# A change to a kernel

A Trainium2 kernel in raw Bass for eight cores. Each change is traced through the code before it is run; then its result is given, and at the end why.

## The reference

~~~python
import numpy as np
import jax
import jax.numpy as jnp
def _softmax(x, axis=-1):
    return jax.nn.softmax(x, axis=axis)
def _gelu(x):
    return jax.nn.gelu(x, approximate=True)
def _silu(x):
    return jax.nn.silu(x)
def _sigmoid(x):
    return jax.nn.sigmoid(x)
def _layernorm(x, axis=-1, eps=1e-5):
    m = jnp.mean(x, axis=axis, keepdims=True)
    v = jnp.var(x, axis=axis, keepdims=True)
    return (x - m) / jnp.sqrt(v + eps)
def _scatter_add(tgt, idx, src, axis=0):
    return tgt.at[idx].add(src)
def _segment_sum(src, seg, n):
    return jax.ops.segment_sum(src, seg, n)
kernel_name = 'mk_seq_preln_d1_jaxref_4096_51372c'
def setup_inputs(seed: int = 0):
    np.random.seed(seed)
    _w = jnp.asarray
    def _L0_attn_setup():
        import jax, jax.numpy as jnp
        import numpy as np
        B, C, L = (64, 512, 4096)
        key = jax.random.key(seed)
        x = jax.random.normal(key, (B, C, L), dtype=jnp.float32)
        return {'x': x}
    _L0_attn_in = _L0_attn_setup()
    def _L0_ffn_setup():
        import jax, jax.numpy as jnp
        import numpy as np
        B, S, DIN, DOUT = (4, 2048, 4096, 4096)
        key = jax.random.key(seed)
        k1, k2, k3 = jax.random.split(key, 3)
        x = jax.random.normal(k1, (B, S, DIN), dtype=jnp.float32)
        bound_w = 1.0 / np.sqrt(DIN)
        weight = jax.random.uniform(k2, (DOUT, DIN), minval=-bound_w, maxval=bound_w, dtype=jnp.float32)
        bias = jax.random.uniform(k3, (DOUT,), minval=-bound_w, maxval=bound_w, dtype=jnp.float32)
        kk = jnp.asarray(1.0, dtype=jnp.float32)
        aa = jnp.asarray(1.0, dtype=jnp.float32)
        return {'x': x, 'weight': weight, 'bias': bias, 'kk': kk, 'aa': aa}
    _L0_ffn_in = _L0_ffn_setup()
    _d = {
        "L0_attn_x": _L0_attn_in["x"],
        "L0_ffn_weight": _L0_ffn_in["weight"],
        "L0_ffn_bias": _L0_ffn_in["bias"],
        "L0_ffn_kk": _L0_ffn_in["kk"],
        "L0_ffn_aa": _L0_ffn_in["aa"],
    }
    _x0 = _d["L0_attn_x"]
    _d["L0_attn_x"] = jax.random.normal(jax.random.fold_in(jax.random.key(seed), 1), (1, 8192, 4096), dtype=_x0.dtype)
    del _x0
    return _d
def reference(L0_attn_x, L0_ffn_weight, L0_ffn_bias, L0_ffn_kk, L0_ffn_aa):
    def _L0_attn_ref(x):
        import jax, jax.numpy as jnp
        import numpy as np
        B, C, L = (64, 512, 4096)
        b, c, l = x.shape
        q = jnp.transpose(x, (2, 0, 1))
        scale = jnp.asarray(c, x.dtype) ** 0.5
        scores = jnp.einsum('lnc,lmc->lnm', q, q) / scale
        prob = jax.nn.softmax(scores, axis=-1)
        msg = jnp.einsum('lnm,lmc->lnc', prob, q)
        return x + jnp.transpose(msg, (1, 2, 0))
    def _L0_ffn_ref(x, weight, bias, kk, aa):
        import jax, jax.numpy as jnp
        import numpy as np
        B, S, DIN, DOUT = (4, 2048, 4096, 4096)
        w_b = aa * jnp.tanh(kk * weight)
        y = jnp.einsum('bsi,oi->bso', x, w_b)
        return y + bias
    x = L0_attn_x
    x = x + _L0_attn_ref(_layernorm(x, axis=-1))
    x = x + _L0_ffn_ref(_layernorm(x, axis=-1), L0_ffn_weight, L0_ffn_bias, L0_ffn_kk, L0_ffn_aa)
    return x
~~~

## The kernel

This version passes the check below.

~~~python
import contextlib
import numpy as np
import ml_dtypes
import concourse.bass as bass
import concourse.mybir as mybir
from concourse.bass_utils import run_bass_kernel_spmd
F32 = mybir.dt.float32
BF16 = mybir.dt.bfloat16
AF = mybir.ActivationFunctionType
ALU = mybir.AluOpType
EPS = 1e-5
NCORES = 8
D = 4096
TOK = 1024
NT = TOK // 128
NOT_ = D // 512
IC = D // 128
NW = 16
WPC = (IC * 512) // NW
NWS = 5
NTO = 16
_NC_CACHE = {}
def build_nc():
    nc = bass.Bass("TRN2", target_bir_lowering=False)
    x_h = nc.dram_tensor("x", [TOK, D], F32, kind="ExternalInput")
    w_h = nc.dram_tensor("w2d", [NOT_ * 128, IC * 512], F32, kind="ExternalInput")
    br_h = nc.dram_tensor("biasrow", [1, D], F32, kind="ExternalInput")
    kk_h = nc.dram_tensor("kk", [128, 1], F32, kind="ExternalInput")
    aa_h = nc.dram_tensor("aa", [128, 1], F32, kind="ExternalInput")
    id_h = nc.dram_tensor("ident", [128, 128], BF16, kind="ExternalInput")
    y_h = nc.dram_tensor("y", [TOK, D], F32, kind="ExternalOutput")
    es = contextlib.ExitStack()
    sb = nc.sbuf_tensor
    h2T = es.enter_context(sb("h2T", [128, NT * D], BF16))
    wp = [es.enter_context(sb(f"wp{i}", [128, IC * 512], BF16)) for i in range(2)]
    xs = [es.enter_context(sb(f"xs{i}", [128, D], F32)) for i in range(2)]
    h2b = es.enter_context(sb("h2b", [128, D], BF16))
    wr = es.enter_context(sb("wring", [128, NWS * WPC], F32))
    kk = es.enter_context(sb("kk_sb", [128, 1], F32))
    aa = es.enter_context(sb("aa_sb", [128, 1], F32))
    ident = es.enter_context(sb("ident_sb", [128, 128], BF16))
    stats = es.enter_context(sb("stats", [128, 96], F32))
    mv = es.enter_context(sb("mv", [128, 2], F32))
    sc = es.enter_context(sb("sc", [128, 8], F32))
    s1a = es.enter_context(sb("s1a", [128, NT], F32))
    b1a = es.enter_context(sb("b1a", [128, NT], F32))
    rbb = [es.enter_context(sb(f"rb{i}", [128, 512], F32)) for i in range(4)]
    outs = [es.enter_context(sb(f"outs{i}", [128, 512], F32)) for i in range(4)]
    ps_acc = [es.enter_context(nc.psum_tensor(f"ps_acc{i}", [128, 512], F32)) for i in range(4)]
    ps_tr = [es.enter_context(nc.psum_tensor(f"ps_tr{i}", [128, 512], F32)) for i in range(2)]
    ps_wu = es.enter_context(nc.psum_tensor("ps_wu", [128, 512], F32))
    sem = nc.semaphore
    s_const = es.enter_context(sem("s_const"))
    s_xin = [es.enter_context(sem(f"s_xin{i}")) for i in range(2)]
    s_rb = [es.enter_context(sem(f"s_rb{i}")) for i in range(4)]
    s_ywr = [es.enter_context(sem(f"s_ywr{i}")) for i in range(4)]
    s_wl = [es.enter_context(sem(f"s_wl{i}")) for i in range(NWS)]
    s_ba = [es.enter_context(sem(f"s_ba{i}")) for i in range(4)]
    s_bb = [es.enter_context(sem(f"s_bb{i}")) for i in range(4)]
    s_v = es.enter_context(sem("s_v"))
    s_sc = es.enter_context(sem("s_sc"))
    s_evT = es.enter_context(sem("s_evT"))
    s_evTo = es.enter_context(sem("s_evTo"))
    s_trT = es.enter_context(sem("s_trT"))
    s_wp = es.enter_context(sem("s_wp"))
    s_grp = es.enter_context(sem("s_grp"))
    s_ev = es.enter_context(sem("s_ev"))
    block = es.enter_context(nc.Block())
    GROUPS = [(ot, t) for ot in range(NOT_) for t in range(NT)]
    NG = len(GROUPS)
    last_g_of_ot = {ot: max(g for g, (o, _) in enumerate(GROUPS) if o == ot)
                    for ot in range(NOT_)}
    evac_after_tile = {t: [] for t in range(NT)}
    late_evacs = []
    prev_tile = 0
    for g, (ot, t) in enumerate(GROUPS[:8]):
        at = max(t + 2, prev_tile)
        if at <= NT - 1:
            evac_after_tile[at].append(g)
            prev_tile = at
        else:
            late_evacs.append(g)
    late_evacs += [g for g in range(8, NG)]
    @block.sync
    def _(sync):
        sync.dma_start(kk[:, :], kk_h[:, :]).then_inc(s_const, 16)
        sync.dma_start(aa[:, :], aa_h[:, :]).then_inc(s_const, 16)
        sync.dma_start(ident[:, :], id_h[:, :]).then_inc(s_const, 16)
        sync.dma_start(xs[0][:, :], x_h[0:128, :]).then_inc(s_xin[0], 16)
        sync.dma_start(xs[1][:, :], x_h[128:256, :]).then_inc(s_xin[1], 16)
        def load_x(t):
            sync.wait_ge(s_sc, 3 * (t - 2) + 3)
            sync.wait_ge(s_v, 4 * (t - 2) + 4)
            sync.dma_start(xs[t % 2][:, :], x_h[t * 128:(t + 1) * 128, :]).then_inc(s_xin[t % 2], 16)
        def rb(g):
            ot, t = GROUPS[g]
            sync.dma_start(rbb[g % 4][:, :],
                           x_h[t * 128:(t + 1) * 128, ot * 512:(ot + 1) * 512]).then_inc(s_rb[g % 4], 16)
        def finish(og):
            oot, ott = GROUPS[og]
            sync.wait_ge(s_ba[og % 4], 16 * (og // 4 + 1))
            sync.dma_start(y_h[ott * 128:(ott + 1) * 128, oot * 512:(oot + 1) * 512],
                           outs[og % 4][:, :]).then_inc(s_ywr[og % 4], 16)
        for g in range(4):
            rb(g)
        load_x(2)
        load_x(3)
        for g in range(4, NG):
            if g <= 7:
                load_x(g)
            sync.wait_ge(s_ev, g - 3)
            finish(g - 4)
            rb(g)
            if g >= NG - 2:
                sync.wait_ge(s_ev, g - 1)
                finish(g - 2)
        for og in range(NG - 2, NG):
            sync.wait_ge(s_ev, og + 1)
            finish(og)
        for i in range(4):
            sync.wait_ge(s_ywr[i], 16 * (NG // 4))
    @block.vector
    def _(vector):
        def emit_evac(g):
            ot, t = GROUPS[g]
            vector.wait_ge(s_grp, g + 1)
            vector.wait_ge(s_rb[g % 4], 16 * (g // 4 + 1))
            if g >= 4:
                vector.wait_ge(s_ywr[g % 4], 16 * ((g - 4) // 4 + 1))
            vector.scalar_tensor_tensor(outs[g % 4][:, :], rbb[g % 4][:, :],
                                        s1a[:, t:t + 1], ps_acc[g % 4][:, :],
                                        ALU.mult, ALU.add)
            vector.drain()
            vector.tensor_scalar(outs[g % 4][:, :], outs[g % 4][:, :],
                                 b1a[:, t:t + 1], None, ALU.add).then_inc(s_ev, 1)
        vector.wait_ge(s_const, 48)
        for t in range(NT):
            p = t % 2
            vector.wait_ge(s_xin[p], 16 * (t // 2 + 1))
            for j in range(8):
                vector.bn_stats(stats[:, 48 * p + 6 * j:48 * p + 6 * j + 6],
                                xs[p][:, 512 * j:512 * (j + 1)])
            vector.drain()
            vector.bn_aggr(mv[:, 0:2], stats[:, 48 * p:48 * p + 48])
            vector.drain()
            vector.tensor_scalar(sc[:, 1:2], mv[:, 1:2], EPS, None, ALU.add).then_inc(s_v, 1)
            vector.wait_ge(s_sc, 3 * t + 1)
            vector.reciprocal(sc[:, 2:3], sc[:, 0:1])
            vector.drain()
            vector.tensor_scalar(s1a[:, t:t + 1], sc[:, 2:3], 2.0, 1.0, ALU.mult, ALU.add)
            vector.scalar_tensor_tensor(b1a[:, t:t + 1], mv[:, 0:1], -2.0, sc[:, 2:3],
                                        ALU.mult, ALU.mult)
            vector.drain()
            vector.tensor_scalar(sc[:, 3:4], mv[:, 1:2], s1a[:, t:t + 1], s1a[:, t:t + 1],
                                 ALU.mult, ALU.mult)
            vector.reciprocal(sc[:, 4:5], s1a[:, t:t + 1])
            vector.drain()
            vector.tensor_mul(sc[:, 2:3], sc[:, 2:3], sc[:, 4:5])
            vector.tensor_scalar(sc[:, 1:2], sc[:, 3:4], EPS, None, ALU.add)
            vector.drain()
            for _ in range(1):
                vector.tensor_scalar(sc[:, 3:4], sc[:, 2:3], sc[:, 2:3], sc[:, 1:2],
                                     ALU.mult, ALU.mult)
                vector.drain()
                vector.tensor_scalar(sc[:, 3:4], sc[:, 3:4], -0.5, 1.5, ALU.mult, ALU.add)
                vector.drain()
                vector.tensor_mul(sc[:, 2:3], sc[:, 2:3], sc[:, 3:4])
                vector.drain()
            vector.tensor_mul(sc[:, 3:4], sc[:, 2:3], aa[:, :])
            vector.drain()
            vector.tensor_mul(sc[:, 6:7], s1a[:, t:t + 1], sc[:, 3:4])
            vector.scalar_tensor_tensor(sc[:, 7:8], mv[:, 0:1], -1.0, s1a[:, t:t + 1],
                                        ALU.mult, ALU.mult)
            vector.drain()
            vector.tensor_mul(sc[:, 7:8], sc[:, 7:8], sc[:, 3:4]).then_inc(s_v, 1)
            vector.drain()
            vector.tensor_scalar(h2b[:, 0:1024], xs[p][:, 0:1024], sc[:, 6:7],
                                 sc[:, 7:8], ALU.mult, ALU.add).then_inc(s_v, 1)
            vector.tensor_scalar(h2b[:, 1024:2048], xs[p][:, 1024:2048], sc[:, 6:7],
                                 sc[:, 7:8], ALU.mult, ALU.add).then_inc(s_v, 1)
            for k in range(1, 8, 2):
                vector.wait_ge(s_trT, 8 * t + k + 1)
                vector.tensor_copy(h2T[:, t * D + k * 512: t * D + (k + 1) * 512],
                                   ps_tr[1][:, :]).then_inc(s_evTo, 1)
            for g in evac_after_tile[t]:
                emit_evac(g)
        for g in late_evacs:
            emit_evac(g)
    @block.scalar
    def _(scalar):
        wl = [0]
        def issue_w():
            w = wl[0]
            while w < NOT_ * NW and w % NWS >= 3:
                w += 1
            if w >= NOT_ * NW:
                return
            ot, j = divmod(w, NW)
            sl = w % NWS
            scalar.dma_start(wr[:, sl * WPC:(sl + 1) * WPC],
                             w_h[ot * 128:(ot + 1) * 128, j * WPC:(j + 1) * WPC]).then_inc(s_wl[sl], 16)
            wl[0] = w + 1
        def tanh_batch(ot, lo=0, hi=NTO):
            for jop in range(lo, hi):
                w = ot * NW + jop
                sl = w % NWS
                scalar.wait_ge(s_wl[sl], 16 * (w // NWS + 1))
                scalar.activation(wp[ot % 2][:, jop * WPC:(jop + 1) * WPC],
                                  wr[:, sl * WPC:(sl + 1) * WPC],
                                  AF.Tanh, bias=0.0, scale=kk[:, :]).then_inc(s_wp, 1)
                scalar.drain()
                if sl < 3:
                    issue_w()
        def tile_block(t):
            scalar.wait_ge(s_v, 4 * t + 1)
            scalar.activation(sc[:, 0:1], sc[:, 1:2], AF.Sqrt).then_inc(s_sc, 1)
            scalar.drain()
            scalar.wait_ge(s_v, 4 * t + 2)
            if t > 0:
                scalar.wait_ge(s_trT, 8 * t)
            scalar.activation(h2b[:, 2048:3072], xs[t % 2][:, 2048:3072], AF.Identity,
                              bias=sc[:, 7:8], scale=sc[:, 6:7]).then_inc(s_sc, 1)
            scalar.activation(h2b[:, 3072:D], xs[t % 2][:, 3072:D], AF.Identity,
                              bias=sc[:, 7:8], scale=sc[:, 6:7]).then_inc(s_sc, 1)
            for k in range(0, 8, 2):
                scalar.wait_ge(s_trT, 8 * t + k + 1)
                scalar.copy(h2T[:, t * D + k * 512: t * D + (k + 1) * 512],
                            ps_tr[0][:, :]).then_inc(s_evT, 1)
        scalar.wait_ge(s_const, 48)
        scalar.wait_ge(s_xin[0], 16)
        for _ in range(3):
            issue_w()
        tile_block(0)
        tanh_batch(0)
        for t in range(1, NT):
            tile_block(t)
            if 1 <= t <= 4:
                tanh_batch(1, 4 * (t - 1), 4 * t)
        for ot in range(2, NOT_):
            scalar.wait_ge(s_grp, last_g_of_ot[ot - 2] + 1)
            tanh_batch(ot)
    @block.tensor
    def _(tensor):
        tensor.wait_ge(s_const, 48)
        for _ in range(60):
            tensor.matmul(ps_wu[:, 0:128], ident[:, :], ident[:, :], start=True, stop=True)
        for j in range(NWS):
            tensor.wait_ge(s_wl[j], 16)
            for _ in range(3):
                tensor.matmul(ps_wu[:, 0:128], ident[:, :], ident[:, :], start=True, stop=True)
        trg_ctr = [0]
        def emit_tg(t):
            for k in range(8):
                if k == 0:
                    tensor.wait_ge(s_v, 4 * t + 3)
                elif k == 2:
                    tensor.wait_ge(s_v, 4 * t + 4)
                elif k == 4:
                    tensor.wait_ge(s_sc, 3 * t + 2)
                elif k == 6:
                    tensor.wait_ge(s_sc, 3 * t + 3)
                trg = trg_ctr[0]
                if trg >= 2:
                    u = trg - 2
                    tensor.wait_ge(s_evT if u % 2 == 0 else s_evTo, u // 2 + 1)
                for q in range(4):
                    ic = 4 * k + q
                    mm = tensor.matmul(ps_tr[trg % 2][:, q * 128:(q + 1) * 128],
                                       h2b[:, ic * 128:(ic + 1) * 128], ident[:, :],
                                       start=True, stop=True)
                mm.then_inc(s_trT, 1)
                trg_ctr[0] += 1
        emitted_t = set()
        for g, (ot, t) in enumerate(GROUPS):
            first_of_ot = (t <= 1)
            if t not in emitted_t:
                emit_tg(t)
                emitted_t.add(t)
            if not first_of_ot:
                tensor.wait_ge(s_wp, NTO * (ot + 1))
            if ot > 0:
                tensor.wait_ge(s_evT, 4 * (t + 1))
                tensor.wait_ge(s_evTo, 4 * (t + 1))
            if g >= 4:
                tensor.wait_ge(s_ev, g - 3)
            for ic in range(IC):
                if first_of_ot and ic % 8 == 0:
                    tensor.wait_ge(s_wp, NTO * ot + ic // 2 + 4)
                if ot == 0 and ic % 4 == 0:
                    k = ic // 4
                    tensor.wait_ge(s_evT if k % 2 == 0 else s_evTo,
                                   4 * t + k // 2 + 1)
                mm = tensor.matmul(ps_acc[g % 4][:, :],
                                   h2T[:, t * D + ic * 128: t * D + (ic + 1) * 128],
                                   wp[ot % 2][:, ic * 512:(ic + 1) * 512],
                                   start=(ic == 0), stop=(ic == IC - 1))
            mm.then_inc(s_grp, 1)
    @block.gpsimd
    def _(gpsimd):
        gpsimd.wait_ge(s_const, 48)
        gpsimd.wait_ge(s_xin[0], 16)
        def issue_piece(w):
            ot, j = divmod(w, NW)
            sl = w % NWS
            if w >= NWS:
                gpsimd.wait_ge(s_wp, w - NWS + 1)
            gpsimd.dma_start(wr[:, sl * WPC:(sl + 1) * WPC],
                             w_h[ot * 128:(ot + 1) * 128,
                                 j * WPC:(j + 1) * WPC]).then_inc(s_wl[sl], 16)
        def evens(ot):
            for j in range(NW):
                w = ot * NW + j
                if w % NWS >= 3:
                    issue_piece(w)
        evens(0)
        evens(1)
        for g in range(NG):
            ot = g // NT
            if g % NT == 0 and ot + 1 >= 2 and ot + 1 < NOT_:
                evens(ot + 1)
            oot, ott = GROUPS[g]
            gpsimd.wait_ge(s_ev, g + 1)
            gpsimd.dma_start(outs[g % 4][:, :],
                             bass.AP(br_h, oot * 512, [[0, 128], [1, 512]]),
                             accum_op=ALU.add).then_inc(s_ba[g % 4], 16)
    es.close()
    return nc
def kernel(L0_attn_x, L0_ffn_weight, L0_ffn_bias, L0_ffn_kk, L0_ffn_aa):
    x = np.asarray(L0_attn_x, np.float32).reshape(8192, D)
    W = np.asarray(L0_ffn_weight, np.float32)
    bias = np.asarray(L0_ffn_bias, np.float32)
    kk_v = np.float32(np.asarray(L0_ffn_kk))
    aa_v = np.float32(np.asarray(L0_ffn_aa))
    w2d = np.ascontiguousarray(
        W.T.reshape(IC, 128, NOT_, 512).transpose(2, 1, 0, 3).reshape(NOT_ * 128, IC * 512))
    biasrow = np.ascontiguousarray(bias.reshape(1, D))
    kk_b = np.full((128, 1), kk_v, np.float32)
    aa_b = np.full((128, 1), aa_v, np.float32)
    ident = np.eye(128, dtype=ml_dtypes.bfloat16)
    if "nc" not in _NC_CACHE:
        _NC_CACHE["nc"] = build_nc()
    nc = _NC_CACHE["nc"]
    in_maps = []
    for c in range(NCORES):
        in_maps.append({
            "x": x[c * TOK:(c + 1) * TOK, :],
            "w2d": w2d,
            "biasrow": biasrow,
            "kk": kk_b,
            "aa": aa_b,
            "ident": ident,
        })
    res = run_bass_kernel_spmd(nc, in_maps, core_ids=list(range(NCORES)))
    out = np.concatenate([np.asarray(r["y"]) for r in res.results], axis=0)
    return out.reshape(1, 8192, D).astype(np.float32, copy=False)
~~~

## The check

Each version is built for the chip and then run in the instruction-level simulator with its race detector on. The run must end, and the outputs must be finite and agree with the reference within bounds. A version can fail by a data race, a semaphore race, a deadlock, NaN or inf, wrong values, a read of memory that it has not written, or a refusal by the build. The simulator fills memory that was never written with NaN and refuses most reads of bytes that still belong to an earlier tile.

## Change 1, to the kernel above

~~~diff
--- before.py
+++ after.py
@@ -6,6 +6,7 @@
 from concourse.bass_utils import run_bass_kernel_spmd
 F32 = mybir.dt.float32
 BF16 = mybir.dt.bfloat16
+I32 = mybir.dt.int32
 AF = mybir.ActivationFunctionType
 ALU = mybir.AluOpType
 EPS = 1e-5
@@ -13,316 +14,350 @@
 D = 4096
 TOK = 1024
 NT = TOK // 128
-NOT_ = D // 512
-IC = D // 128
-NW = 16
-WPC = (IC * 512) // NW
-NWS = 5
-NTO = 16
+NO = D // 512
+PPB = 16
+PW = 1024
+NCH = 4
+CW = D // NCH
+RING = 4
+NBANK = 6
+NRB = 4
+RS_MAGIC = float(0x5F1FFFF9)
+RS_A = 2.38924456
+RS_C = 0.703952253
+RS_B = 3.0 / (RS_C * RS_C)
+RS_K = 0.5 * RS_C * RS_C * RS_C
 _NC_CACHE = {}
+ARRIVAL = [("x", 0), ("w", 1), ("x", 1), ("w", 3), ("x", 2), ("w", 3), ("x", 3), ("w", 3),
+           ("x", 4), ("w", 3), ("x", 5), ("w", 8), ("x", 6), ("w", 6), ("x", 7)]
+JOIN = [1, 4, 7, 10, 13, 16]
+EARLY = 5
+JOIN6 = 4
+JOIN7 = 9
+POOL_TILES = 6
+def tensor_order():
+    todo = []
+    joined = []
+    for p in range(PPB + 1):
+        for t, j in enumerate(JOIN):
+            if j == p:
+                todo.append(("T", t))
+                todo += [("U", t, 0, q) for q in range(p)]
+                joined.append(t)
+        if p < PPB:
+            todo += [("U", t, 0, p) for t in joined]
+    for p in range(PPB):
+        for t, j in ((6, JOIN6), (7, JOIN7)):
+            if j == p:
+                todo.append(("T", t))
+                todo += [("U", t, 0, q) for q in range(PPB)]
+        todo += [("U", t, 1, p) for t in range(EARLY)]
+    for ot in range(1, NO):
+        for t in range(EARLY if ot == 1 else 0, NT):
+            todo += [("U", t, ot, p) for p in range(PPB)]
+    return todo
 def build_nc():
     nc = bass.Bass("TRN2", target_bir_lowering=False)
     x_h = nc.dram_tensor("x", [TOK, D], F32, kind="ExternalInput")
-    w_h = nc.dram_tensor("w2d", [NOT_ * 128, IC * 512], F32, kind="ExternalInput")
+    w_h = nc.dram_tensor("wpieces", [NO * PPB * 128, PW], F32, kind="ExternalInput")
     br_h = nc.dram_tensor("biasrow", [1, D], F32, kind="ExternalInput")
     kk_h = nc.dram_tensor("kk", [128, 1], F32, kind="ExternalInput")
     aa_h = nc.dram_tensor("aa", [128, 1], F32, kind="ExternalInput")
     id_h = nc.dram_tensor("ident", [128, 128], BF16, kind="ExternalInput")
     y_h = nc.dram_tensor("y", [TOK, D], F32, kind="ExternalOutput")
     es = contextlib.ExitStack()
-    sb = nc.sbuf_tensor
-    h2T = es.enter_context(sb("h2T", [128, NT * D], BF16))
-    wp = [es.enter_context(sb(f"wp{i}", [128, IC * 512], BF16)) for i in range(2)]
-    xs = [es.enter_context(sb(f"xs{i}", [128, D], F32)) for i in range(2)]
-    h2b = es.enter_context(sb("h2b", [128, D], BF16))
-    wr = es.enter_context(sb("wring", [128, NWS * WPC], F32))
-    kk = es.enter_context(sb("kk_sb", [128, 1], F32))
-    aa = es.enter_context(sb("aa_sb", [128, 1], F32))
-    ident = es.enter_context(sb("ident_sb", [128, 128], BF16))
-    stats = es.enter_context(sb("stats", [128, 96], F32))
-    mv = es.enter_context(sb("mv", [128, 2], F32))
-    sc = es.enter_context(sb("sc", [128, 8], F32))
-    s1a = es.enter_context(sb("s1a", [128, NT], F32))
-    b1a = es.enter_context(sb("b1a", [128, NT], F32))
-    rbb = [es.enter_context(sb(f"rb{i}", [128, 512], F32)) for i in range(4)]
-    outs = [es.enter_context(sb(f"outs{i}", [128, 512], F32)) for i in range(4)]
-    ps_acc = [es.enter_context(nc.psum_tensor(f"ps_acc{i}", [128, 512], F32)) for i in range(4)]
-    ps_tr = [es.enter_context(nc.psum_tensor(f"ps_tr{i}", [128, 512], F32)) for i in range(2)]
-    ps_wu = es.enter_context(nc.psum_tensor("ps_wu", [128, 512], F32))
-    sem = nc.semaphore
-    s_const = es.enter_context(sem("s_const"))
-    s_xin = [es.enter_context(sem(f"s_xin{i}")) for i in range(2)]
-    s_rb = [es.enter_context(sem(f"s_rb{i}")) for i in range(4)]
-    s_ywr = [es.enter_context(sem(f"s_ywr{i}")) for i in range(4)]
-    s_wl = [es.enter_context(sem(f"s_wl{i}")) for i in range(NWS)]
-    s_ba = [es.enter_context(sem(f"s_ba{i}")) for i in range(4)]
-    s_bb = [es.enter_context(sem(f"s_bb{i}")) for i in range(4)]
-    s_v = es.enter_context(sem("s_v"))
-    s_sc = es.enter_context(sem("s_sc"))
-    s_evT = es.enter_context(sem("s_evT"))
-    s_evTo = es.enter_context(sem("s_evTo"))
-    s_trT = es.enter_context(sem("s_trT"))
-    s_wp = es.enter_context(sem("s_wp"))
-    s_grp = es.enter_context(sem("s_grp"))
-    s_ev = es.enter_context(sem("s_ev"))
+    def sb(name, shape, dt):
+        return es.enter_context(nc.sbuf_tensor(name, shape, dt))
+    h2T = sb("h2T", [128, NT * D], BF16)
+    wp = [sb(f"wp{i}", [128, PPB * PW], BF16) for i in range(2)]
+    xs = [sb(f"xs{i}", [128, D], F32) for i in range(2)]
+    h2b = sb("h2b", [128, D], BF16)
+    wr = [sb(f"wr{i}", [128, PW], F32) for i in range(RING)]
+    rb = [sb(f"rb{i}", [128, 512], F32) for i in range(NRB)]
+    outs = [sb(f"outs{i}", [128, 512], F32) for i in range(NRB)]
+    bb = [sb(f"bb{i}", [128, 512], F32) for i in range(2)]
+    kk = sb("kk_sb", [128, 1], F32)
+    aa = sb("aa_sb", [128, 1], F32)
+    aak = sb("aak", [128, 1], F32)
+    ident = sb("ident_sb", [128, 128], BF16)
+    stats = sb("stats", [128, 48], F32)
+    mv = sb("mv", [128, 2], F32)
+    sc = sb("sc", [128, 8], F32)
+    cf = [sb(f"cf{i}", [128, 2], F32) for i in range(2)]
+    s1a = sb("s1a", [128, NT], F32)
+    b1a = sb("b1a", [128, NT], F32)
+    acc = [es.enter_context(nc.psum_tensor(f"acc{i}", [128, 512], F32)) for i in range(NBANK)]
+    ptr = [es.enter_context(nc.psum_tensor(f"ptr{i}", [128, CW], BF16)) for i in range(2)]
+    def sem(name):
+        return es.enter_context(nc.semaphore(name))
+    s_const = sem("s_const")
+    s_x = [[sem(f"s_x{i}_{c}") for c in range(NCH)] for i in range(2)]
+    s_w = [sem(f"s_w{i}") for i in range(RING)]
+    s_rb = [sem(f"s_rb{i}") for i in range(NRB)]
+    s_bb = [sem(f"s_bb{i}") for i in range(2)]
+    s_y = [sem(f"s_y{i}") for i in range(NRB)]
+    s_cf = sem("s_cf")
+    s_nA = sem("s_nA")
+    s_nP = sem("s_nP")
+    s_tr = sem("s_tr")
+    s_eA = sem("s_eA")
+    s_eD = sem("s_eD")
+    s_wt = sem("s_wt")
+    s_grp = sem("s_grp")
+    s_ev = sem("s_ev")
+    todo = tensor_order()
+    opened, closed = [], []
+    for u in todo:
+        if u[0] == "U" and u[3] == 0:
+            opened.append((u[1], u[2]))
+        if u[0] == "U" and u[3] == PPB - 1:
+            closed.append((u[1], u[2]))
+    bank_of = {g: i % NBANK for i, g in enumerate(opened)}
+    nth = {g: i for i, g in enumerate(closed)}
+    bank_free = {g: nth[opened[i - NBANK]] + 1 for i, g in enumerate(opened) if i >= NBANK}
+    last_of = {ot: max(nth[g] for g in closed if g[1] == ot) for ot in range(NO)}
+    NG = len(closed)
+    def act_chunks(t):
+        return (0, 1) if t < POOL_TILES else (0, 1, 2, 3)
+    nA, nP = {}, {}
+    for t in range(NT):
+        for c in range(NCH):
+            if c in act_chunks(t):
+                nA[t, c] = len(nA) + 1
+            else:
+                nP[t, c] = len(nP) + 1
+    def wait_normalized(eng, t, c):
+        if (t, c) in nA:
+            eng.wait_ge(s_nA, nA[t, c])
+        else:
+            eng.wait_ge(s_nP, nP[t, c])
+    def wait_transposed(eng, t, c):
+        eng.wait_ge(s_eA if c % 2 == 0 else s_eD, 2 * t + c // 2 + 1)
     block = es.enter_context(nc.Block())
-    GROUPS = [(ot, t) for ot in range(NOT_) for t in range(NT)]
-    NG = len(GROUPS)
-    last_g_of_ot = {ot: max(g for g, (o, _) in enumerate(GROUPS) if o == ot)
-                    for ot in range(NOT_)}
-    evac_after_tile = {t: [] for t in range(NT)}
-    late_evacs = []
-    prev_tile = 0
-    for g, (ot, t) in enumerate(GROUPS[:8]):
-        at = max(t + 2, prev_tile)
-        if at <= NT - 1:
-            evac_after_tile[at].append(g)
-            prev_tile = at
-        else:
-            late_evacs.append(g)
-    late_evacs += [g for g in range(8, NG)]
     @block.sync
     def _(sync):
+        sync.dma_start(ident[:, :], id_h[:, :]).then_inc(s_const, 16)
         sync.dma_start(kk[:, :], kk_h[:, :]).then_inc(s_const, 16)
         sync.dma_start(aa[:, :], aa_h[:, :]).then_inc(s_const, 16)
-        sync.dma_start(ident[:, :], id_h[:, :]).then_inc(s_const, 16)
-        sync.dma_start(xs[0][:, :], x_h[0:128, :]).then_inc(s_xin[0], 16)
-        sync.dma_start(xs[1][:, :], x_h[128:256, :]).then_inc(s_xin[1], 16)
         def load_x(t):
-            sync.wait_ge(s_sc, 3 * (t - 2) + 3)
-            sync.wait_ge(s_v, 4 * (t - 2) + 4)
-            sync.dma_start(xs[t % 2][:, :], x_h[t * 128:(t + 1) * 128, :]).then_inc(s_xin[t % 2], 16)
-        def rb(g):
-            ot, t = GROUPS[g]
-            sync.dma_start(rbb[g % 4][:, :],
-                           x_h[t * 128:(t + 1) * 128, ot * 512:(ot + 1) * 512]).then_inc(s_rb[g % 4], 16)
-        def finish(og):
-            oot, ott = GROUPS[og]
-            sync.wait_ge(s_ba[og % 4], 16 * (og // 4 + 1))
-            sync.dma_start(y_h[ott * 128:(ott + 1) * 128, oot * 512:(oot + 1) * 512],
-                           outs[og % 4][:, :]).then_inc(s_ywr[og % 4], 16)
-        for g in range(4):
-            rb(g)
-        load_x(2)
-        load_x(3)
-        for g in range(4, NG):
-            if g <= 7:
-                load_x(g)
-            sync.wait_ge(s_ev, g - 3)
-            finish(g - 4)
-            rb(g)
-            if g >= NG - 2:
-                sync.wait_ge(s_ev, g - 1)
-                finish(g - 2)
-        for og in range(NG - 2, NG):
-            sync.wait_ge(s_ev, og + 1)
-            finish(og)
-        for i in range(4):
-            sync.wait_ge(s_ywr[i], 16 * (NG // 4))
+            for c in range(NCH):
+                if t >= 2:
+                    wait_normalized(sync, t - 2, c)
+                sync.dma_start(xs[t % 2][:, c * CW:(c + 1) * CW],
+                               x_h[t * 128:(t + 1) * 128, c * CW:(c + 1) * CW]).then_inc(s_x[t % 2][c], 16)
+        def load_w(w):
+            if w >= RING:
+                sync.wait_ge(s_wt, w - RING + 1)
+            sync.dma_start(wr[w % RING][:, :],
+                           w_h[w * 128:(w + 1) * 128, :]).then_inc(s_w[w % RING], 16)
+        w = 0
+        for kind, n in ARRIVAL:
+            if kind == "x":
+                load_x(n)
+            else:
+                for _ in range(n):
+                    load_w(w)
+                    w += 1
+        while w < NO * PPB:
+            load_w(w)
+            w += 1
+        for i in range(NG - NT, NG):
+            t, ot = closed[i]
+            sync.wait_ge(s_ev, i + 1)
+            sync.dma_start(y_h[t * 128:(t + 1) * 128, ot * 512:(ot + 1) * 512],
+                           outs[i % NRB][:, :]).then_inc(s_y[i % NRB], 16)
+        for i in range(NRB):
+            sync.wait_ge(s_y[i], 16 * (NG // NRB))
+    @block.gpsimd
+    def _(gpsimd):
+        def normalize(t):
+            gpsimd.wait_ge(s_cf, t + 1)
+            for c in (2, 3):
+                if t > 0:
+                    gpsimd.wait_ge(s_tr, 4 * (t - 1) + c + 1)
+                gpsimd.tensor_scalar(h2b[:, c * CW:(c + 1) * CW], xs[t % 2][:, c * CW:(c + 1) * CW],
+                                     cf[t % 2][:, 0:1], cf[t % 2][:, 1:2],
+                                     ALU.mult, ALU.add).then_inc(s_nP, 1)
+        def load_bias(ot):
+            if ot >= 2:
+                gpsimd.wait_ge(s_ev, last_of[ot - 2] + 1)
+            gpsimd.dma_start(bb[ot % 2][:, :],
+                             bass.AP(br_h, ot * 512, [[0, 128], [1, 512]])).then_inc(s_bb[ot % 2], 16)
+        def load_res(i):
+            t, ot = closed[i]
+            if i >= NRB:
+                gpsimd.wait_ge(s_ev, i - NRB + 1)
+            gpsimd.dma_start(rb[i % NRB][:, :],
+                             x_h[t * 128:(t + 1) * 128, ot * 512:(ot + 1) * 512]).then_inc(s_rb[i % NRB], 16)
+        for t in range(POOL_TILES):
+            normalize(t)
+        load_bias(0)
+        load_bias(1)
+        for i in range(NRB):
+            load_res(i)
+        for i in range(NG):
+            t, ot = closed[i]
+            gpsimd.wait_ge(s_ev, i + 1)
+            if i < NG - NT:
+                gpsimd.dma_start(y_h[t * 128:(t + 1) * 128, ot * 512:(ot + 1) * 512],
+                                 outs[i % NRB][:, :]).then_inc(s_y[i % NRB], 16)
+            if i + NRB < NG:
+                load_res(i + NRB)
+            for o in range(2, NO):
+                if last_of[o - 2] == i:
+                    load_bias(o)
     @block.vector
     def _(vector):
-        def emit_evac(g):
-            ot, t = GROUPS[g]
-            vector.wait_ge(s_grp, g + 1)
-            vector.wait_ge(s_rb[g % 4], 16 * (g // 4 + 1))
-            if g >= 4:
-                vector.wait_ge(s_ywr[g % 4], 16 * ((g - 4) // 4 + 1))
-            vector.scalar_tensor_tensor(outs[g % 4][:, :], rbb[g % 4][:, :],
-                                        s1a[:, t:t + 1], ps_acc[g % 4][:, :],
+        def rsqrt(v, y, tmp):
+            vector.tensor_scalar(y.bitcast(I32), v.bitcast(I32), -0.5, RS_MAGIC, ALU.mult, ALU.add)
+            vector.drain()
+            vector.tensor_scalar(tmp, y, y, v, ALU.mult, ALU.mult)
+            vector.drain()
+            vector.scalar_tensor_tensor(y, tmp, -RS_A, y, ALU.add, ALU.mult)
+            vector.drain()
+            vector.tensor_scalar(tmp, y, y, v, ALU.mult, ALU.mult)
+            vector.drain()
+            vector.scalar_tensor_tensor(y, tmp, -RS_B, y, ALU.add, ALU.mult)
+            vector.drain()
+        def coefficients(t):
+            p = t % 2
+            for c in range(NCH):
+                vector.wait_ge(s_x[p][c], 16 * (t // 2 + 1))
+                for j in range(2):
+                    k = 2 * c + j
+                    vector.bn_stats(stats[:, 6 * k:6 * k + 6], xs[p][:, 512 * k:512 * (k + 1)])
+            vector.drain()
+            vector.bn_aggr(mv[:, 0:2], stats[:, 0:48])
+            vector.drain()
+            mean, var = mv[:, 0:1], mv[:, 1:2]
+            v, y, tmp, s6 = sc[:, 0:1], sc[:, 1:2], sc[:, 2:3], sc[:, 3:4]
+            s1 = s1a[:, t:t + 1]
+            vector.tensor_scalar(v, var, EPS, None, ALU.add)
+            vector.drain()
+            rsqrt(v, y, tmp)
+            vector.tensor_scalar(s1, y, 2.0 * RS_K, 1.0, ALU.mult, ALU.add)
+            vector.tensor_scalar(b1a[:, t:t + 1], y, mean, -2.0 * RS_K, ALU.mult, ALU.mult)
+            vector.drain()
+            vector.tensor_scalar(tmp, var, s1, s1, ALU.mult, ALU.mult)
+            vector.drain()
+            vector.tensor_scalar(v, tmp, EPS, None, ALU.add)
+            vector.drain()
+            rsqrt(v, y, tmp)
+            if t >= 2:
+                for c in range(NCH):
+                    wait_normalized(vector, t - 2, c)
+            vector.tensor_scalar(cf[p][:, 0:1], y, s1, aak[:, :], ALU.mult, ALU.mult)
+            vector.drain()
+            vector.tensor_scalar(cf[p][:, 1:2], cf[p][:, 0:1], mean, -1.0,
+                                 ALU.mult, ALU.mult).then_inc(s_cf, 1)
+        def evict_transposed(t):
+            for c in (1, 3):
+                vector.wait_ge(s_tr, 4 * t + c + 1)
+                vector.tensor_copy(h2T[:, t * D + c * CW:t * D + (c + 1) * CW],
+                                   ptr[1][:, :]).then_inc(s_eD, 1)
+        def evict(i):
+            t, ot = closed[i]
+            r, o = rb[i % NRB], outs[i % NRB]
+            vector.wait_ge(s_rb[i % NRB], 16 * (i // NRB + 1))
+            vector.wait_ge(s_bb[ot % 2], 16 * (ot // 2 + 1))
+            vector.scalar_tensor_tensor(r[:, :], r[:, :], s1a[:, t:t + 1], bb[ot % 2][:, :],
                                         ALU.mult, ALU.add)
             vector.drain()
-            vector.tensor_scalar(outs[g % 4][:, :], outs[g % 4][:, :],
-                                 b1a[:, t:t + 1], None, ALU.add).then_inc(s_ev, 1)
+            if i >= NRB:
+                vector.wait_ge(s_y[i % NRB], 16 * (i // NRB))
+            vector.wait_ge(s_grp, i + 1)
+            vector.scalar_tensor_tensor(o[:, :], acc[bank_of[t, ot]][:, :], b1a[:, t:t + 1], r[:, :],
+                                        ALU.add, ALU.add).then_inc(s_ev, 1)
         vector.wait_ge(s_const, 48)
+        vector.tensor_scalar(aak[:, :], aa[:, :], RS_K, None, ALU.mult)
+        done = 0
         for t in range(NT):
-            p = t % 2
-            vector.wait_ge(s_xin[p], 16 * (t // 2 + 1))
-            for j in range(8):
-                vector.bn_stats(stats[:, 48 * p + 6 * j:48 * p + 6 * j + 6],
-                                xs[p][:, 512 * j:512 * (j + 1)])
-            vector.drain()
-            vector.bn_aggr(mv[:, 0:2], stats[:, 48 * p:48 * p + 48])
-            vector.drain()
-            vector.tensor_scalar(sc[:, 1:2], mv[:, 1:2], EPS, None, ALU.add).then_inc(s_v, 1)
-            vector.wait_ge(s_sc, 3 * t + 1)
-            vector.reciprocal(sc[:, 2:3], sc[:, 0:1])
-            vector.drain()
-            vector.tensor_scalar(s1a[:, t:t + 1], sc[:, 2:3], 2.0, 1.0, ALU.mult, ALU.add)
-            vector.scalar_tensor_tensor(b1a[:, t:t + 1], mv[:, 0:1], -2.0, sc[:, 2:3],
-                                        ALU.mult, ALU.mult)
-            vector.drain()
-            vector.tensor_scalar(sc[:, 3:4], mv[:, 1:2], s1a[:, t:t + 1], s1a[:, t:t + 1],
-                                 ALU.mult, ALU.mult)
-            vector.reciprocal(sc[:, 4:5], s1a[:, t:t + 1])
-            vector.drain()
-            vector.tensor_mul(sc[:, 2:3], sc[:, 2:3], sc[:, 4:5])
-            vector.tensor_scalar(sc[:, 1:2], sc[:, 3:4], EPS, None, ALU.add)
-            vector.drain()
-            for _ in range(1):
-                vector.tensor_scalar(sc[:, 3:4], sc[:, 2:3], sc[:, 2:3], sc[:, 1:2],
-                                     ALU.mult, ALU.mult)
-                vector.drain()
-                vector.tensor_scalar(sc[:, 3:4], sc[:, 3:4], -0.5, 1.5, ALU.mult, ALU.add)
-                vector.drain()
-                vector.tensor_mul(sc[:, 2:3], sc[:, 2:3], sc[:, 3:4])
-                vector.drain()
-            vector.tensor_mul(sc[:, 3:4], sc[:, 2:3], aa[:, :])
-            vector.drain()
-            vector.tensor_mul(sc[:, 6:7], s1a[:, t:t + 1], sc[:, 3:4])
-            vector.scalar_tensor_tensor(sc[:, 7:8], mv[:, 0:1], -1.0, s1a[:, t:t + 1],
-                                        ALU.mult, ALU.mult)
-            vector.drain()
-            vector.tensor_mul(sc[:, 7:8], sc[:, 7:8], sc[:, 3:4]).then_inc(s_v, 1)
-            vector.drain()
-            vector.tensor_scalar(h2b[:, 0:1024], xs[p][:, 0:1024], sc[:, 6:7],
-                                 sc[:, 7:8], ALU.mult, ALU.add).then_inc(s_v, 1)
-            vector.tensor_scalar(h2b[:, 1024:2048], xs[p][:, 1024:2048], sc[:, 6:7],
-                                 sc[:, 7:8], ALU.mult, ALU.add).then_inc(s_v, 1)
-            for k in range(1, 8, 2):
-                vector.wait_ge(s_trT, 8 * t + k + 1)
-                vector.tensor_copy(h2T[:, t * D + k * 512: t * D + (k + 1) * 512],
-                                   ps_tr[1][:, :]).then_inc(s_evTo, 1)
-            for g in evac_after_tile[t]:
-                emit_evac(g)
-        for g in late_evacs:
-            emit_evac(g)
+            coefficients(t)
+            evict_transposed(t)
+            if t >= 5:
+                upto = next((j for j, u in enumerate(todo) if u == ("T", t + 1)), len(todo))
+                n = sum(1 for u in todo[:upto] if u[0] == "U" and u[3] == PPB - 1) if t + 1 < NT else done
+                while done < n:
+                    evict(done)
+                    done += 1
+        while done < NG:
+            evict(done)
+            done += 1
     @block.scalar
     def _(scalar):
-        wl = [0]
-        def issue_w():
-            w = wl[0]
-            while w < NOT_ * NW and w % NWS >= 3:
-                w += 1
-            if w >= NOT_ * NW:
-                return
-            ot, j = divmod(w, NW)
-            sl = w % NWS
-            scalar.dma_start(wr[:, sl * WPC:(sl + 1) * WPC],
-                             w_h[ot * 128:(ot + 1) * 128, j * WPC:(j + 1) * WPC]).then_inc(s_wl[sl], 16)
-            wl[0] = w + 1
-        def tanh_batch(ot, lo=0, hi=NTO):
-            for jop in range(lo, hi):
-                w = ot * NW + jop
-                sl = w % NWS
-                scalar.wait_ge(s_wl[sl], 16 * (w // NWS + 1))
-                scalar.activation(wp[ot % 2][:, jop * WPC:(jop + 1) * WPC],
-                                  wr[:, sl * WPC:(sl + 1) * WPC],
-                                  AF.Tanh, bias=0.0, scale=kk[:, :]).then_inc(s_wp, 1)
-                scalar.drain()
-                if sl < 3:
-                    issue_w()
-        def tile_block(t):
-            scalar.wait_ge(s_v, 4 * t + 1)
-            scalar.activation(sc[:, 0:1], sc[:, 1:2], AF.Sqrt).then_inc(s_sc, 1)
-            scalar.drain()
-            scalar.wait_ge(s_v, 4 * t + 2)
-            if t > 0:
-                scalar.wait_ge(s_trT, 8 * t)
-            scalar.activation(h2b[:, 2048:3072], xs[t % 2][:, 2048:3072], AF.Identity,
-                              bias=sc[:, 7:8], scale=sc[:, 6:7]).then_inc(s_sc, 1)
-            scalar.activation(h2b[:, 3072:D], xs[t % 2][:, 3072:D], AF.Identity,
-                              bias=sc[:, 7:8], scale=sc[:, 6:7]).then_inc(s_sc, 1)
-            for k in range(0, 8, 2):
-                scalar.wait_ge(s_trT, 8 * t + k + 1)
-                scalar.copy(h2T[:, t * D + k * 512: t * D + (k + 1) * 512],
-                            ps_tr[0][:, :]).then_inc(s_evT, 1)
+        def tanh_piece(w):
+            ot, p = divmod(w, PPB)
+            if p == 0 and ot >= 2:
+                scalar.wait_ge(s_grp, last_of[ot - 2] + 1)
+            scalar.wait_ge(s_w[w % RING], 16 * (w // RING + 1))
+            scalar.activation(wp[ot % 2][:, p * PW:(p + 1) * PW], wr[w % RING][:, :],
+                              AF.Tanh, bias=0.0, scale=kk[:, :]).then_inc(s_wt, 1)
+        def normalize(t):
+            scalar.wait_ge(s_cf, t + 1)
+            for c in act_chunks(t):
+                if t > 0:
+                    scalar.wait_ge(s_tr, 4 * (t - 1) + c + 1)
+                scalar.activation(h2b[:, c * CW:(c + 1) * CW], xs[t % 2][:, c * CW:(c + 1) * CW],
+                                  AF.Identity, bias=cf[t % 2][:, 1:2],
+                                  scale=cf[t % 2][:, 0:1]).then_inc(s_nA, 1)
+        def evict_transposed(t):
+            for c in (0, 2):
+                scalar.wait_ge(s_tr, 4 * t + c + 1)
+                scalar.copy(h2T[:, t * D + c * CW:t * D + (c + 1) * CW],
+                            ptr[0][:, :]).then_inc(s_eA, 1)
         scalar.wait_ge(s_const, 48)
-        scalar.wait_ge(s_xin[0], 16)
-        for _ in range(3):
-            issue_w()
-        tile_block(0)
-        tanh_batch(0)
-        for t in range(1, NT):
-            tile_block(t)
-            if 1 <= t <= 4:
-                tanh_batch(1, 4 * (t - 1), 4 * t)
-        for ot in range(2, NOT_):
-            scalar.wait_ge(s_grp, last_g_of_ot[ot - 2] + 1)
-            tanh_batch(ot)
+        w = 0
+        tile = 0
+        for kind, n in ARRIVAL:
+            if kind == "w":
+                for _ in range(n):
+                    tanh_piece(w)
+                    w += 1
+                normalize(tile)
+                evict_transposed(tile)
+                tile += 1
+        normalize(tile)
+        evict_transposed(tile)
+        while w < NO * PPB:
+            tanh_piece(w)
+            w += 1
     @block.tensor
     def _(tensor):
         tensor.wait_ge(s_const, 48)
         for _ in range(60):
-            tensor.matmul(ps_wu[:, 0:128], ident[:, :], ident[:, :], start=True, stop=True)
-        for j in range(NWS):
-            tensor.wait_ge(s_wl[j], 16)
-            for _ in range(3):
-                tensor.matmul(ps_wu[:, 0:128], ident[:, :], ident[:, :], start=True, stop=True)
-        trg_ctr = [0]
-        def emit_tg(t):
-            for k in range(8):
-                if k == 0:
-                    tensor.wait_ge(s_v, 4 * t + 3)
-                elif k == 2:
-                    tensor.wait_ge(s_v, 4 * t + 4)
-                elif k == 4:
-                    tensor.wait_ge(s_sc, 3 * t + 2)
-                elif k == 6:
-                    tensor.wait_ge(s_sc, 3 * t + 3)
-                trg = trg_ctr[0]
-                if trg >= 2:
-                    u = trg - 2
-                    tensor.wait_ge(s_evT if u % 2 == 0 else s_evTo, u // 2 + 1)
-                for q in range(4):
-                    ic = 4 * k + q
-                    mm = tensor.matmul(ps_tr[trg % 2][:, q * 128:(q + 1) * 128],
-                                       h2b[:, ic * 128:(ic + 1) * 128], ident[:, :],
-                                       start=True, stop=True)
-                mm.then_inc(s_trT, 1)
-                trg_ctr[0] += 1
-        emitted_t = set()
-        for g, (ot, t) in enumerate(GROUPS):
-            first_of_ot = (t <= 1)
-            if t not in emitted_t:
-                emit_tg(t)
-                emitted_t.add(t)
-            if not first_of_ot:
-                tensor.wait_ge(s_wp, NTO * (ot + 1))
-            if ot > 0:
-                tensor.wait_ge(s_evT, 4 * (t + 1))
-                tensor.wait_ge(s_evTo, 4 * (t + 1))
-            if g >= 4:
-                tensor.wait_ge(s_ev, g - 3)
-            for ic in range(IC):
-                if first_of_ot and ic % 8 == 0:
-                    tensor.wait_ge(s_wp, NTO * ot + ic // 2 + 4)
-                if ot == 0 and ic % 4 == 0:
-                    k = ic // 4
-                    tensor.wait_ge(s_evT if k % 2 == 0 else s_evTo,
-                                   4 * t + k // 2 + 1)
-                mm = tensor.matmul(ps_acc[g % 4][:, :],
-                                   h2T[:, t * D + ic * 128: t * D + (ic + 1) * 128],
-                                   wp[ot % 2][:, ic * 512:(ic + 1) * 512],
-                                   start=(ic == 0), stop=(ic == IC - 1))
-            mm.then_inc(s_grp, 1)
-    @block.gpsimd
-    def _(gpsimd):
-        gpsimd.wait_ge(s_const, 48)
-        gpsimd.wait_ge(s_xin[0], 16)
-        def issue_piece(w):
-            ot, j = divmod(w, NW)
-            sl = w % NWS
-            if w >= NWS:
-                gpsimd.wait_ge(s_wp, w - NWS + 1)
-            gpsimd.dma_start(wr[:, sl * WPC:(sl + 1) * WPC],
-                             w_h[ot * 128:(ot + 1) * 128,
-                                 j * WPC:(j + 1) * WPC]).then_inc(s_wl[sl], 16)
-        def evens(ot):
-            for j in range(NW):
-                w = ot * NW + j
-                if w % NWS >= 3:
-                    issue_piece(w)
-        evens(0)
-        evens(1)
-        for g in range(NG):
-            ot = g // NT
-            if g % NT == 0 and ot + 1 >= 2 and ot + 1 < NOT_:
-                evens(ot + 1)
-            oot, ott = GROUPS[g]
-            gpsimd.wait_ge(s_ev, g + 1)
-            gpsimd.dma_start(outs[g % 4][:, :],
-                             bass.AP(br_h, oot * 512, [[0, 128], [1, 512]]),
-                             accum_op=ALU.add).then_inc(s_ba[g % 4], 16)
+            tensor.matmul(acc[0][:, 0:128], ident[:, :], ident[:, :], start=True, stop=True)
+        seen_w = 0
+        seen_t = set()
+        for u in todo:
+            if u[0] == "T":
+                t = u[1]
+                for c in range(NCH):
+                    wait_normalized(tensor, t, c)
+                    i = 4 * t + c
+                    if i >= 2:
+                        wait_transposed(tensor, (i - 2) // 4, (i - 2) % 4)
+                    for q in range(8):
+                        mm = tensor.transpose(ptr[i % 2][:, q * 128:(q + 1) * 128],
+                                              h2b[:, c * CW + q * 128:c * CW + (q + 1) * 128], ident[:, :])
+                    mm.then_inc(s_tr, 1)
+                continue
+            _, t, ot, p = u
+            if ot * PPB + p >= seen_w:
+                seen_w = ot * PPB + p + 1
+                tensor.wait_ge(s_wt, seen_w)
+            if (t, p // 4) not in seen_t:
+                seen_t.add((t, p // 4))
+                wait_transposed(tensor, t, p // 4)
+            if p == 0 and (t, ot) in bank_free:
+                tensor.wait_ge(s_ev, bank_free[t, ot])
+            for q in range(2):
+                k = 2 * p + q
+                mm = tensor.matmul(acc[bank_of[t, ot]][:, :],
+                                   h2T[:, t * D + k * 128:t * D + (k + 1) * 128],
+                                   wp[ot % 2][:, k * 512:(k + 1) * 512],
+                                   start=(k == 0), stop=(k == 2 * PPB - 1))
+            if p == PPB - 1:
+                mm.then_inc(s_grp, 1)
     es.close()
     return nc
 def kernel(L0_attn_x, L0_ffn_weight, L0_ffn_bias, L0_ffn_kk, L0_ffn_aa):
@@ -331,8 +366,8 @@
     bias = np.asarray(L0_ffn_bias, np.float32)
     kk_v = np.float32(np.asarray(L0_ffn_kk))
     aa_v = np.float32(np.asarray(L0_ffn_aa))
-    w2d = np.ascontiguousarray(
-        W.T.reshape(IC, 128, NOT_, 512).transpose(2, 1, 0, 3).reshape(NOT_ * 128, IC * 512))
+    wpieces = np.ascontiguousarray(
+        W.T.reshape(PPB, 2, 128, NO, 512).transpose(3, 0, 2, 1, 4).reshape(NO * PPB * 128, PW))
     biasrow = np.ascontiguousarray(bias.reshape(1, D))
     kk_b = np.full((128, 1), kk_v, np.float32)
     aa_b = np.full((128, 1), aa_v, np.float32)
@@ -344,7 +379,7 @@
     for c in range(NCORES):
         in_maps.append({
             "x": x[c * TOK:(c + 1) * TOK, :],
-            "w2d": w2d,
+            "wpieces": wpieces,
             "biasrow": biasrow,
             "kk": kk_b,
             "aa": aa_b,
~~~

### Trace

1. Hunks in order.
- I32 is added, along with new constants (RING 4, NBANK 6, NRB 4, RS_*), the ARRIVAL list and `tensor_order()`.
- Weights become `wpieces`, 128 pieces of [128, 1024].
- SBUF: `wring` becomes four `wr`; `bb`, `aak` and `cf` are new; `stats` shrinks.
- PSUM: six `acc` banks and two bf16 `ptr`; `ps_wu` is gone.
- Semaphores are new per chunk, ring slot and stage.
- Host-side tables appear: `opened`, `closed`, `bank_of`, `nth`, `bank_free`, `last_of`.
- All five engine bodies are rewritten, and the host weight layout changes.

2. Space. Large tensors: h2T 65536, wp 65536, xs 32768, h2b 8192, wr 16384, rb 8192, outs 8192, bb 4096, in all 208896 bytes. Small ones: 12 + 256 + 192 + 8 + 32 + 16 + 64 = 580. The total is 209476. The old total was 208896 + 752 = 209648, so the new one is smaller. PSUM: each `ptr` is 1024 × 2 = 2048 bytes, one bank, and 6 + 2 = 8 banks. It fits.

3. Operand legality. The PE transpose has bf16 input and bf16 output; the Trainium skill's PSUM page says a transpose writes the input dtype, in pairs that stay aligned for unit step and even runs. Each 128-column run is even and starts on a 4-byte boundary. GpSimd's `tensor_scalar` touches only `xs`, `cf` and `h2b`, all SBUF. VectorE's evict takes one tensor from PSUM (`acc`). Nothing illegal shows here.

4. Arithmetic. Is the rsqrt scaled rightly? With r the approximation, the first correction leaves y = -r/C. The second gives (r²v - 3)/C² · (-r/C) = r(3 - r²v)/C³, and RS_K = 0.5·C³ turns it into a Newton step. `s1 = 2*RS_K*y + 1`, `b1a = -2*RS_K*mean*y`, and `cf` takes `aak = aa*RS_K`. With batch 1 the attention doubles its input, so these match the reference. Every dependent pair inside `rsqrt` has a `vector.drain()`. The magic number rounds slightly in fp32, which the two corrections absorb. Values are sound.

5. Host layout. `W.T.reshape(16, 2, 128, 8, 512).transpose(3, 0, 2, 1, 4)` gives rows (ot, p, partition) and columns (q, 512). Piece w = ot*16 + p holds contraction blocks 2p and 2p+1, which the tensor loop reads as `k = 2*p + q`. Agrees.

6. Normalization chain. xs chunk reuse: `wait_normalized(sync, t - 2, c)` follows `s_cf`, which follows all bn_stats of that tile. `cf[p]` is rewritten only after all four chunks of t-2. h2b chunk c is rewritten after `s_tr >= 4*(t-1)+c+1`. nA counts 1..20 (two each for tiles 0..5, four for 6 and 7), nP 1..12, in engine order. `ptr` is rewritten for i after the evict of i-2. All ordered by waits.

7. Start-up order between ACT, sync and PE. `T0` comes at p=1, so PE runs T0 and U(0,0,0..3), needing s_wt up to 4. ACT does piece 0, normalize 0, evict 0, then pieces 1..3, normalize 1. T1 at p=4 then has what it needs. T2 at 7 follows pieces 4..6, T3 at 10 follows 7..9, T4 at 13 follows 10..12. T5 at 16 follows U through piece 15, while ACT runs 13..20 before normalize 5; pieces 16..20 have ot=1 and no `s_grp` wait. Sync's x7 comes after w26, which needs s_wt >= 23, reached after evict 5. No cycle so far.

8. Banks. Could `acc` be handed out while its holder is still open? Run `tensor_order()`. The first phase opens (0,0), (1,0), (2,0), (3,0), (4,0), (5,0): indices 0..5, banks 0..5. They close as closed[0..4] at p=15 and closed[5] after T5 at p=16.

9. Second phase, p=0: `todo += [("U", t, 1, p) for t in range(EARLY)]` opens (0,1)..(4,1): indices 6..10, banks 0..4. Their `bank_free` values are 1..5, satisfied by evictions 0..4, which VectorE does in `if t >= 5`. There n = 6 closes precede T6, so evicts 0..5 run after `evict_transposed(5)`; `evict(4)` waits on `s_y[0]`, stored by GpSimd after its six normalizes. Good.

10. Second phase, p=4: T6, then (6,0) opens as index 11, bank 5. `bank_free` is nth[(5,0)] + 1 = 6, met by evict 5. (6,0) runs all 16 pieces and becomes closed[6].

11. Second phase, p=9: T7, then (7,0) opens as index 12. `bank_of` = 12 % 6 = 0, and opened[12 - 6] = opened[6] = (0,1). Is (0,1) closed by then? Its pieces advance one per p, so at this point it has had p = 0..8 and its piece 15 comes only at p=15. The closed list continues: closed[7] = (7,0) here at p=9, and closed[8] = (0,1) at p=15. So `bank_free[(7,0)]` = nth[(0,1)] + 1 = 9.

12. Follow that wait. At U(7,0,0), `tensor.wait_ge(s_ev, bank_free[t, ot])` asks for s_ev >= 9. Only VectorE's `evict` raises s_ev, and evict(7) first needs `s_grp >= 8`. At this point PE has closed seven groups, so s_grp is 7 and s_ev can reach at most 7. The eighth close is (7,0) itself, the ninth is (0,1), and both lie behind the wait in PE's own stream. The five early groups pin banks 0..4, so bank 5, freed by (6,0), is the one available, but the round-robin never gives it to (7,0).

13. Can any other engine break it? VectorE completes `evict_transposed(7)` and then blocks in evict(7) on s_grp >= 8. GpSimd blocks at `gpsimd.wait_ge(s_ev, i + 1)` with i = 7. ACT blocks at ot=2 on `s_grp >= last_of[0] + 1` = 8, and sync waits on s_wt. The cycle stands.

14. Remaining places. `rb` reload waits s_ev i-3; `outs` reuse waits `s_y` at 16*(i//4); bias slots reload after `last_of[ot-2] + 1` evictions. The s_y slots are written by GpSimd, then sync for the last eight, each ordered by s_ev. No race shows before the stall.

15. Weighing. The only fault found is the wait of (7,0) for the eviction of (0,1), which closes later on the same queue. It depends on program order alone, so it happens on every schedule. The forecast is a hang at T7's first accumulation in the second phase, with no earlier failure visible.

Verdict before the run: it deadlocks (chance of passing: 3 in 100).

### Result

The version deadlocked.

~~~text
DeadlockException: Deadlock detected!
simulate(): machine quiescent with 5 timeline(s) still parked — deadlock:
  Core 0: DVE waits for PE, PE waits for DVE.
  Core 0: DVE is stuck at I-1151 (EventSemaphore, just before kernel.py:269): s_grp (Sem130) is 7 and must be >= 8. PE I-2678 (Matmult, kernel.py:355) would add 1, but comes 35 instructions after I-2643, where PE is stuck; 56 more instructions would add to it.
  Core 0: PE is stuck at I-2643 (EventSemaphore, just before kernel.py:355): s_ev (Sem131) is 7 and must be >= 9. DVE I-1152 (TensorScalarPtr, kernel.py:269) would add 1, but comes 1 instruction after I-1151, where DVE is stuck; 56 more instructions would add to it.
  Core 0: PL is stuck at I-441 (EventSemaphore, just before kernel.py:202): s_ev (Sem131) is 7 and must be >= 8. DVE I-1152 (TensorScalarPtr, kernel.py:269) would add 1, but comes 1 instruction after I-1151, where DVE is stuck; 56 more instructions would add to it.
  Core 0: SP is stuck at I-173 (EventSemaphore, just before kernel.py:151): s_wt (Sem129) is 32 and must be >= 33. ACT I-1692 (Activation, kernel.py:293) would add 1, but comes 2 instructions after I-1690, where ACT is stuck; 95 more instructions would add to it.
  Core 0: ACT is stuck at I-1690 (EventSemaphore, just before kernel.py:293): s_grp (Sem130) is 7 and must be >= 8. PE I-2678 (Matmult, kernel.py:355) would add 1, but comes 35 instructions after I-2643, where PE is stuck; 56 more instructions would add to it.
~~~

## Trying a fix

Steps 11 and 12 already found it. The message matches: PE waits for s_ev 9 with 7 evicted, and DVE waits for s_grp 8 with 7 closed. Round-robin `bank_of` set it off. A repair must hand out banks in the order of closing, so (7,0) takes bank 5 after (6,0).

~~~diff
--- before.py
+++ after.py
@@ -107,13 +107,17 @@
     s_ev = sem("s_ev")
     todo = tensor_order()
-    opened, closed = [], []
+    closed = []
+    bank_of, bank_free = {}, {}
+    free = [(b, 0) for b in range(NBANK)]
     for u in todo:
         if u[0] == "U" and u[3] == 0:
-            opened.append((u[1], u[2]))
+            bank, need = free.pop(0)
+            bank_of[u[1], u[2]] = bank
+            if need:
+                bank_free[u[1], u[2]] = need
         if u[0] == "U" and u[3] == PPB - 1:
             closed.append((u[1], u[2]))
-    bank_of = {g: i % NBANK for i, g in enumerate(opened)}
+            free.append((bank_of[u[1], u[2]], len(closed)))
     nth = {g: i for i, g in enumerate(closed)}
-    bank_free = {g: nth[opened[i - NBANK]] + 1 for i, g in enumerate(opened) if i >= NBANK}
     last_of = {ot: max(nth[g] for g in closed if g[1] == ot) for ot in range(NO)}
     NG = len(closed)
~~~

(7,0) takes bank 5 and waits for s_ev 7, which evict(6) raises before T7. Group (5,1) then takes bank 5 at s_ev 8, and (6,1) bank 0 at 9. Every wait names a group closed earlier in PE's stream, and at most six groups are open. Space and the order of closing stay as they were. The risk left is a race or wrong values in the part that the hang hid; none is found. Chance of passing: 88 in 100.

The patched version stopped with an error in the simulator.

~~~text
RuntimeError: Attempt to update semaphore #119 s_y0 but it's being used by a software dma
~~~

### A second try, on top of the first

The bank deadlock no longer shows; the simulator now stops on s_y0, which it reports as in use by a software DMA. GpSimd stores results 0 to 55 with `.then_inc(s_y[i % NRB], 16)`, and a DMA from the Pool queue is a software DMA. Sync stores the last eight, 56 to 63, by hardware descriptors on the same four semaphores; 56 is the first on s_y0. Change 1 brought this split in. No other semaphore is shared so: s_w and s_x belong to sync, s_rb and s_bb to GpSimd. A repair must give sync's stores semaphores of their own, which keeps the split. `evict(i)` must then wait for sync's store from 60 on, with counts 16 * ((i - 56) // 4) = 16, and sync must wait for 32 per slot at the end.

~~~diff
--- before.py
+++ after.py
@@ -97,4 +97,5 @@
     s_bb = [sem(f"s_bb{i}") for i in range(2)]
     s_y = [sem(f"s_y{i}") for i in range(NRB)]
+    s_z = [sem(f"s_z{i}") for i in range(NRB)]
     s_cf = sem("s_cf")
     s_nA = sem("s_nA")
@@ -170,7 +171,8 @@
             sync.wait_ge(s_ev, i + 1)
             sync.dma_start(y_h[t * 128:(t + 1) * 128, ot * 512:(ot + 1) * 512],
-                           outs[i % NRB][:, :]).then_inc(s_y[i % NRB], 16)
+                           outs[i % NRB][:, :]).then_inc(s_z[i % NRB], 16)
         for i in range(NRB):
-            sync.wait_ge(s_y[i], 16 * (NG // NRB))
+            sync.wait_ge(s_y[i], 16 * ((NG - NT) // NRB))
+            sync.wait_ge(s_z[i], 16 * (NT // NRB))
     @block.gpsimd
     def _(gpsimd):
@@ -268,5 +270,7 @@
                                         ALU.mult, ALU.add)
             vector.drain()
-            if i >= NRB:
+            if i >= NG - NT + NRB:
+                vector.wait_ge(s_z[i % NRB], 16 * ((i - NG + NT) // NRB))
+            elif i >= NRB:
                 vector.wait_ge(s_y[i % NRB], 16 * (i // NRB))
             vector.wait_ge(s_grp, i + 1)
~~~

Every s_y increment now comes from GpSimd and every s_z increment from sync. GpSimd makes 14 stores per slot, so s_y ends at 224, which evictions 56 to 59 await. Evictions 60 to 63 await s_z 16, and s_z ends at 32. Four more semaphores fit. The new risk is a wrong count, which would hang or race on `outs`; the counts agree. Output values remain unproven. Chance of passing: 91 in 100.

The patched version passed the check.

The run confirms both patches together: no deadlock, no refusal of a shared semaphore, and outputs within bounds; the patched version was not run on a chip. The first patch cures the deadlock. The second gives the simulator no shared semaphore to refuse; nothing printed shows that a chip would go wrong on the sharing. Handing out banks in the order of closing is one repair, not the only one: it is enough that (7,0) gets a bank whose last holder closed before it. The split of the stores between GpSimd and sync, the six banks and the order of `tensor_order()` stay; the cost is four more semaphores. The first try's "none is found" missed sync's stores on `s_y`, which were already printed.

## Why change 1 failed

The first fault is the one that steps 11 and 12 found. A wait cannot be met when its increment, here VectorE's on s_ev, itself needs an instruction behind the wait in the waiting engine's own stream. This comes from the code and the message. A chip would hang too (not run there); the Trainium skill's page on debugging hangs names unsatisfiable semaphore waits as a cause.

Before the change, PE finished each group before it opened the next, so groups closed in the order in which they opened. `ps_acc[g % 4]` with `s_ev >= g - 3` then always waited for a group already closed.

The second fault, hidden by the first, has a rule that the second run showed: the simulator refuses an update by sync's hardware DMA of a semaphore that GpSimd's software DMAs use, even where s_ev orders the stores. The kernel before the change kept to it, with `s_ywr` raised by sync alone and `s_ba` by GpSimd alone.

The trace in hindsight. The forecast was right, and by the right cause. Steps 11 and 12 decided it. Step 13's values for GpSimd (s_ev >= 8) and ACT (s_grp >= 8) are confirmed as well. Recounted and holding: 208896 + 580 bytes, 20 and 12 normalizations, and s_wt >= 23 for piece 26.

The trace named no second fault. Step 14 saw that GpSimd and then sync increment `s_y`, and asked only whether s_ev orders them. It does, but the simulator refuses the sharing itself, as the first try's run showed once the deadlock was gone. The patched version gives sync's stores `s_z`.

To carry over. When a change interleaves accumulation groups so that they close in another order than they open, list both orders and, for each bank reuse, check that the previous holder closes before the new group's wait on the same engine. Where two engines share out one stream of DMAs, check too that a semaphore raised by GpSimd's DMAs is raised by no other engine's.
